# A change to a kernel

A Trainium2 kernel in Tile. Each change is traced through the code before it is run; then its result is given, and at the end why.

## The inputs

From the reference program:

~~~python
kernel_name = 'mk_prb_d1_jaxref_r4_309c20'
def setup_inputs(seed: int=0):
    np.random.seed(seed)
    _w = jnp.asarray
    def _L0_attn_setup():
        import jax, jax.numpy as jnp
        import numpy as np
        B, T, C = (8, 256, 512)
        def wkv(time_decay, time_first, k, v):
            w = -jnp.exp(time_decay)
            u = time_first
            b, t, c = k.shape
            k_t = jnp.transpose(k, (1, 0, 2))
            v_t = jnp.transpose(v, (1, 0, 2))
            def step(carry, kv):
                p, q, o = carry
                kt, vt = kv
                no = jnp.maximum(o, u + kt)
                A = jnp.exp(o - no)
                Bc = jnp.exp(u + kt - no)
                y = (A * p + Bc * vt) / (A * q + Bc)
                no2 = jnp.maximum(w + o, kt)
                A2 = jnp.exp(w + o - no2)
                B2 = jnp.exp(kt - no2)
                return ((A2 * p + B2 * vt, A2 * q + B2, no2), y)
            init = (jnp.zeros((b, c), k.dtype), jnp.zeros((b, c), k.dtype), jnp.full((b, c), -1e+38, k.dtype))
            _, y = jax.lax.scan(step, init, (k_t, v_t))
            return jnp.transpose(y, (1, 0, 2))
        key = jax.random.key(seed)
        k1, k2, k3, k4, k5 = jax.random.split(key, 5)
        x = jax.random.normal(k1, (B, T, C), dtype=jnp.float32)
        W_rvk = jax.random.normal(k2, (3 * C, C), dtype=jnp.float32) / np.sqrt(C).astype(np.float32)
        W_out = jax.random.normal(k3, (C, C), dtype=jnp.float32) / np.sqrt(C).astype(np.float32)
        time_decay = jax.random.normal(k4, (C,), dtype=jnp.float32) * 0.1
        time_first = jax.random.normal(k5, (C,), dtype=jnp.float32) * 0.1
        return {'x': x, 'W_rvk': W_rvk, 'W_out': W_out, 'time_decay': time_decay, 'time_first': time_first}
    _L0_attn_in = _L0_attn_setup()
    def _L0_ffn_setup():
        import jax, jax.numpy as jnp
        import numpy as np
        B, S, H = (2, 512, 512)
        INTER = 256
        N_ROUTED = 8
        ZERO = 4
        TOTAL = N_ROUTED + ZERO
        TOP_K = 2
        SCALE = 1.5
        key = jax.random.key(seed)
        k0, k1, k2, k3, k4, k5 = jax.random.split(key, 6)
        w = 0.02
        return {'hidden_states': jax.random.normal(k0, (B, S, H), jnp.float32), 'classifier_w': jax.random.normal(k1, (TOTAL, H), jnp.float32) * w, 'e_score_correction_bias': jax.random.normal(k2, (TOTAL,), jnp.float32) * w, 'gate_w': jax.random.normal(k3, (N_ROUTED, INTER, H), jnp.float32) * w, 'up_w': jax.random.normal(k4, (N_ROUTED, INTER, H), jnp.float32) * w, 'down_w': jax.random.normal(k5, (N_ROUTED, H, INTER), jnp.float32) * w}
    _L0_ffn_in = _L0_ffn_setup()
    _d = {'L0_attn_x': _L0_attn_in['x'], 'L0_attn_W_rvk': _L0_attn_in['W_rvk'], 'L0_attn_W_out': _L0_attn_in['W_out'], 'L0_attn_time_decay': _L0_attn_in['time_decay'], 'L0_attn_time_first': _L0_attn_in['time_first'], 'L0_ffn_classifier_w': _L0_ffn_in['classifier_w'], 'L0_ffn_e_score_correction_bias': _L0_ffn_in['e_score_correction_bias'], 'L0_ffn_gate_w': _L0_ffn_in['gate_w'], 'L0_ffn_up_w': _L0_ffn_in['up_w'], 'L0_ffn_down_w': _L0_ffn_in['down_w']}
    _x0 = _d['L0_attn_x']
    _d['L0_attn_x'] = jax.random.normal(jax.random.fold_in(jax.random.key(seed), 1), (1, 2048, 512), dtype=_x0.dtype)
    del _x0
    return _d
~~~

## The kernel

This version passes the check below. Parts that the changes do not touch are left out, as marked.

~~~python
from contextlib import ExitStack
import numpy as np
import concourse.bass as bass
import concourse.tile as tile
from concourse import mybir
from concourse._compat import with_exitstack
from concourse.masks import make_identity, make_upper_triangular
F32 = mybir.dt.float32
BF16 = mybir.dt.bfloat16
I32 = mybir.dt.int32
U16 = mybir.dt.uint16
AF = mybir.ActivationFunctionType
ALU = mybir.AluOpType
AX = mybir.AxisListType
SP = mybir.EngineType.SP
P = 128
T = 2048
C = 512
CC = C // P
TB = 512
NTB = T // TB
NJ = TB // P
NT = T // P
E = 8
ET = 12
INTER = 256
IC = INTER // P
SCALE = 1.5
EPS = 1e-5
LOW = -3.0e38
O_INIT = -1.0e38
MIXED = 2
GROUP = 32
TILES = 23
MIXED_AT = (3, 7)
MAX_TILES = 40
FAR = 8192.0
NV = 5
HALF = TB // 2
QW = 32
@with_exitstack
def layer(ctx: ExitStack, tc: tile.TileContext, x, w_rvk, w_out, decay, first, cls, ebias, gu, down, out):
    nc = tc.nc
    def pool(name, bufs, **kw):
        return ctx.enter_context(tc.tile_pool(name=name, bufs=bufs, **kw))
    const = pool("const", 1)
    keep = pool("keep", 1)
    xyp = pool("xy", 5)
    ewp = pool("ew", 3)
    gathered = pool("gathered", 3)
    rows = pool("rows", 3)
    basep = pool("base", 3)
    small = pool("small", 2)
    kvp = pool("kv", 5)
    erp = pool("er", 6)
    sump = pool("sums", 1)
    five = pool("five", 2)
    dram = pool("dram", 1, space=bass.MemoryType.DRAM)
    psum = dict(space=bass.MemoryType.PSUM)
    ps_o = pool("ps_o", 2, **psum)
    early = ExitStack()
    ps_mm, ps_gu, ps_tr = (
        early.enter_context(tc.tile_pool(name=name, bufs=2, **psum)) for name in ("ps_mm", "ps_gu", "ps_tr")
    )
    banks = {}
    def change_banks():
        early.close()
        for name, n in (("gu", 1), ("p2", 1), ("p1", 2), ("p3", 1), ("pr", 1)):
            banks[name] = pool(f"ps_{name}", n, **psum)
    def bank(name, label, shape=(TB,)):
        return banks[name].tile([P, *shape], F32, tag=name, name=label)
    routing = ExitStack()
    rp = routing.enter_context(tc.tile_pool(name="route", bufs=1))
    xs = dram.tile([T, C], F32, tag="xs", name="xs")
    xt = {}
    def load_x(b):
        if b < 3:
            t = ewp.tile([P, NJ, C], F32, tag="gw", name=f"x{b}")
        else:
            t = xyp.tile([P, NJ, C], F32, tag="xy", name=f"x{b}")
        for j in range(NJ):
            i = b * NJ + j
            nc.sync.dma_start(t[:, j, :], x[i * P : (i + 1) * P, :])
            xt[i] = t[:, j, :]
    wrvk_sb = {}
    def load_w(n):
        wrvk_sb[n] = keep.tile([P, CC, C], F32, tag=f"wrvk{n}", name=f"wrvk{n}")
        nc.sync.dma_start(wrvk_sb[n], w_rvk[n])
    load_x(0)
    load_w(0)
    cls_sb = const.tile([P, CC, QW], F32, tag="cls", name="cls_sb")
    nc.sync.dma_start(cls_sb, cls)
    load_x(1)
    load_x(2)
    load_x(3)
    load_w(2)
    load_w(1)
    bias_sb = const.tile([P, ET], F32, tag="bias", name="bias_sb")
    nc.sync.dma_start(bias_sb, ebias.partition_broadcast(P))
    wdec = const.tile([P, CC], F32, tag="wdec", name="wdec")
    nc.sync.dma_start(wdec, decay)
    first_sb = const.tile([P, CC], F32, tag="first", name="first_sb")
    nc.sync.dma_start(first_sb, first)
    wout_sb = keep.tile([P, CC, C], F32, tag="wout", name="wout_sb")
    nc.sync.dma_start(wout_sb, w_out)
    def store_xn(b):
        for j in range(NJ):
            i = b * NJ + j
            nc.sync.dma_start(xs[i * P : (i + 1) * P, :], xt[i])
    ones = const.tile([P, P], BF16, tag="ones", name="ones")
    nc.vector.memset(ones, 1.0)
    blank = basep.tile([P, C], F32, tag="base", name="blank")
    nc.gpsimd.memset(blank, 0.0)
    def begin_output():
        nc.gpsimd.tensor_copy(spare[:, 1:2], mx[:, 0:1])
        for b in range(NTB):
            bs = slice(b * TB, (b + 1) * TB)
            nc.gpsimd.dma_start(out[bs, :], x[bs, :])
        nc.gpsimd.dma_start(out[T:, :], blank)
    ident = const.tile([P, P], F32, tag="ident", name="ident")
    make_identity(nc, ident)
    eps_sb = const.tile([P, 2], F32, tag="eps", name="eps_sb")
    nc.gpsimd.memset(eps_sb[:, 0:1], EPS)
    halves = const.tile([P, 2, ET], F32, tag="halves", name="halves")
    by_half = ident.rearrange("p (t c e) -> p t c e", t=2, c=2)
    nc.gpsimd.tensor_add(halves, by_half[:, :, 0, :ET], by_half[:, :, 1, :ET])
    before = const.tile([P, P], BF16, tag="before", name="before")
    make_upper_triangular(nc, before, 1.0, diag=False)
    rank = const.tile([P, ET], F32, tag="rank", name="rank")
    for n in range(ET):
        nc.gpsimd.memset(rank[:, n : n + 1], float(ET - n))
    def iota(shape, pattern, cm, tag, dt, base=0):
        i32 = rp.tile([P, *shape], I32, tag=f"{tag}_i", name=f"{tag}_i")
        nc.gpsimd.iota(i32, pattern=pattern, base=base, channel_multiplier=cm)
        t = const.tile([P, *shape], dt, tag=tag, name=tag)
        nc.gpsimd.tensor_copy(t, i32)
        return t
# ... lines 138 to 145 left out
    vals = rp.tile([P, 2, NT // 2, NV, 2], BF16, tag="vals", name="vals")
# ... lines 147 to 150 left out
    one8 = rp.tile([P, E], F32, tag="one8", name="one8")
    nc.gpsimd.memset(one8, 1.0)
    hotb = rp.tile([P, NT + 1, E], BF16, tag="hotb", name="hotb")
    nc.gpsimd.memset(hotb[:, NT, :], 0.0)
    state = []
    for c in range(CC):
        s = const.tile([P, 5], F32, tag=f"state{c}", name=f"state{c}")
# ... lines 158 to 161 left out
    mv = const.tile([P, NT, 2], F32, tag="mv", name="mv")
    rstd = const.tile([P, NT], F32, tag="rstd", name="rstd")
    shift = const.tile([P, NT], F32, tag="shift", name="shift")
    xnT = {}
    pl = ps_o.tile([P, NT, ET], F32, tag="o", name="pl")
    def norm(b, js=range(NJ)):
        n = len(js)
        at = slice(b * NJ + js[0], b * NJ + js[0] + n)
        tag = f"{b}_{js[0]}"
        for j in js:
            i = b * NJ + j
            st = small.tile([P, 6], F32, tag="st", name=f"st{i}")
# ... lines 174 to 176 left out
        ve = small.tile([P, n], F32, tag="ve", name=f"ve{tag}")
        nc.vector.tensor_scalar_add(ve, var, EPS)
        sd = small.tile([P, n], F32, tag="sd", name=f"sd{tag}")
        nc.scalar.activation(sd, var, AF.Sqrt, bias=eps_sb[:, 0:1])
        r0 = small.tile([P, n], F32, tag="r0", name=f"r0{tag}")
        nc.vector.reciprocal(r0, sd)
        sq = small.tile([P, n], F32, tag="sq", name=f"sq{tag}")
# ... lines 184 to 197 left out
    def turn_block(b, js=range(NJ)):
        if js[0] == 0:
            xnT[b] = xyp.tile([P, CC, TB], F32, tag="xy", name=f"xnT{b}")
        cols = slice(js[0] * P, (js[-1] + 1) * P)
        for c in range(CC):
            if c % 2 == 0:
                pt = ps_tr.tile([P, TB], F32, tag="tr", name=f"pt{b}_{c}_{js[0]}")
            else:
                pt = ps_gu.tile([P, TB], F32, tag="gu", name=f"pt{b}_{c}_{js[0]}")
            for j in js:
                nc.tensor.transpose(pt[:, j * P : (j + 1) * P], xt[b * NJ + j][:, c * P : (c + 1) * P], ident)
            nc.scalar.copy(xnT[b][:, c, cols], pt[:, cols])
    first_r = {}
    def half_r(c, h):
        if h == 0:
            first_r[c] = ps_mm.tile([P, TB], F32, tag="mm", name=f"pr0_{c}")
# ... lines 214 to 223 left out
        if h == 1:
            kvr[0, c, "r"] = erp.tile([P, TB], F32, tag="r", name=f"r0_{c}")
            nc.scalar.copy(kvr[0, c, "r"], first_r[c])
    lgs = {}
    def logits(b):
        lg = ps_tr.tile([P, HALF], F32, tag="tr", name=f"lg{b}")
# ... lines 230 to 240 left out
        lgs[b] = rows.tile([P, HALF], F32, tag="rb", name=f"lgs{b}")
        nc.scalar.copy(lgs[b], lg)
    def add_halves(b):
        block = pl[:, b * NJ : (b + 1) * NJ, :].rearrange("p (t j) e -> p t j e", t=2)
        for j in range(2):
            nc.tensor.matmul(
                block[:, :, j, :], lgs[b][:, j * P : (j + 1) * P], halves, start=True, stop=True
            )
    yT, kvr = {}, {}
    def project_r(b, c):
        n = f"{b}_{c}"
        ps = ps_mm.tile([P, TB], F32, tag="mm", name=f"pr{n}")
        for k in range(CC):
            nc.tensor.matmul(
                ps,
                wrvk_sb[0][:, k, c * P : (c + 1) * P],
                xnT[b][:, k, :],
                start=(k == 0),
                stop=(k == CC - 1),
            )
            if k < CC - 1:
                yield
        kvr[b, c, "r"] = erp.tile([P, TB], F32, tag="r", name=f"r{n}")
        nc.scalar.copy(kvr[b, c, "r"], ps)
        yield
    def scan(b, c):
        n = f"{b}_{c}"
        s = state[c]
        w, cf = wdec[:, c : c + 1], cfac[:, c : c + 1]
        k = kvr[b, c, "k"]
        if c == 0:
            yT[b] = xyp.tile([P, CC, TB], F32, tag="xy", name=f"yT{b}")
        obv = wk1.tile([P, 5, TB + 1], F32, tag="obv", name=f"obv{n}")
        nc.vector.tensor_copy(obv[:, :, 0:1], s.unsqueeze(2))
        o, bs, bvs = (obv[:, m, 0:TB] for m in range(3))
        o2, b2, bv, sq, sp = (obv[:, m, 1 : TB + 1] for m in range(5))
        nc.vector.tensor_tensor_scan(o2, w.to_broadcast([P, TB]), k, s[:, 0:1], ALU.add, ALU.max)
        a2 = wk1.tile([P, TB], F32, tag="a2", name=f"a2{n}")
        nc.vector.scalar_tensor_tensor(a2, o, w, k, ALU.add, ALU.subtract)
        yield
        nc.scalar.activation(b2, a2, AF.Relu)
        nc.scalar.activation(a2, a2, AF.Relu, scale=-1.0)
        nc.scalar.activation(b2, b2, AF.Exp, scale=-1.0)
        nc.scalar.activation(a2, a2, AF.Exp, scale=-1.0)
        yield
        v = kvr[b, c, "v"]
        nc.vector.tensor_mul(bv, b2, v)
        nc.vector.tensor_tensor_scan(sq, bs, a2, s[:, 3:4], ALU.add, ALU.mult)
        nc.vector.tensor_tensor_scan(sp, bvs, a2, s[:, 4:5], ALU.add, ALU.mult)
        er = kvr[b, c, "r"]
        nc.scalar.activation(er, er, AF.Exp, scale=-1.0)
        num = yT[b][:, c, :]
        nc.vector.scalar_tensor_tensor(a2, b2, cf, sq, ALU.mult, ALU.add)
        nc.vector.scalar_tensor_tensor(er, er, 1.0, a2, ALU.add, ALU.mult)
        nc.vector.scalar_tensor_tensor(num, bv, cf, sp, ALU.mult, ALU.add)
        yield
        if b + 1 < NTB:
            nc.scalar.copy(s.unsqueeze(2), obv[:, :, TB : TB + 1])
        def divide(h):
            hs = slice(h * HALF, (h + 1) * HALF)
            nc.vector.reciprocal(er[:, hs], er[:, hs])
            if h == 1:
                nc.vector.tensor_mul(num, num, er)
        for h in range(2):
            divisions.append(lambda h=h: divide(h))
            if (b, c) in units[-3:]:
                divide_some(len(divisions))
                yield
    divisions = []
    def divide_some(n):
        for _ in range(min(n, len(divisions))):
            divisions.pop(0)()
    wsum = {}
    left, owed = {}, []
    def weights(m, k):
        return wrvk_sb[m][:, 2 * k : 2 * k + 2, :]
    def sum_weights():
        for n in (2, 3, 4):
            wsum[n] = sump.tile([P, 2, C], F32, tag=f"T{n}", name=f"T{n}")
        nc.vector.tensor_sub(wsum[3], weights(1, 1), weights(1, 0))
        nc.vector.tensor_add(wsum[2], wsum[3], weights(2, 0))
        nc.vector.tensor_sub(wsum[4], weights(2, 1), wsum[2])
    def sum_first_weights():
        wsum[1] = weights(1, 0)
        nc.vector.tensor_sub(wsum[1], weights(1, 0), weights(2, 0))
    rsum = {}
    def r_weights(k, n):
        both = wrvk_sb[0][:, 2 * k : 2 * k + 2, :].rearrange("p k (q w n) -> p k q w n", q=2, w=2)
        return both[:, :, :, 1 - n, :]
    def sum_r_weights(first):
        def new(n):
            t = sump.tile([P, TB], F32, tag=f"R{n}", name=f"R{n}")
            rsum[n] = t.rearrange("p (k q n) -> p k q n", k=2, q=2)
        if first:
            new(3)
            rsum[1] = r_weights(0, 1)
            nc.vector.tensor_sub(rsum[3], r_weights(1, 1), r_weights(0, 1))
            nc.vector.tensor_sub(rsum[1], r_weights(0, 1), r_weights(0, 0))
        else:
            new(2)
            new(4)
            nc.vector.tensor_add(rsum[2], rsum[3], r_weights(0, 0))
            nc.vector.tensor_sub(rsum[4], r_weights(1, 0), rsum[2])
    def part(b, k, t):
        return xnT[b][:, 2 * k : 2 * k + 2, t * HALF : (t + 1) * HALF]
    def sum_tokens(b, n):
        S = {}
        if b in left:
            S = left[b]
        left[b] = S
        S[n] = sump.tile([P, 2, HALF], F32, tag=f"S{n}", name=f"S{n}_{b}")
        if n == 1:
            nc.vector.tensor_add(S[1], part(b, 0, 1), part(b, 1, 1))
        elif n == 2:
            nc.vector.tensor_sub(S[2], S[1], part(b, 0, 0))
        elif n == 3:
            nc.vector.tensor_sub(S[3], part(b, 0, 0), part(b, 0, 1))
        else:
            nc.vector.tensor_sub(S[4], part(b, 1, 0), S[2])
    def factors(b, n):
        return {
            1: lambda: (part(b, 0, 0), weights(2, 0)),
            2: lambda: (part(b, 1, 0), weights(2, 1)),
            3: lambda: (left[b][4], weights(1, 1)),
            4: lambda: (part(b, 1, 1), wsum[4]),
            5: lambda: (left[b][1], wsum[1]),
            6: lambda: (left[b][2], wsum[2]),
            7: lambda: (left[b][3], wsum[3]),
        }[n]()
    def r_factors(b, n):
        w = {
            1: lambda: r_weights(0, 0),
            2: lambda: r_weights(1, 0),
            3: lambda: r_weights(1, 1),
            4: lambda: rsum[4],
            5: lambda: rsum[1],
            6: lambda: rsum[2],
            7: lambda: rsum[3],
        }[n]()
        return factors(b, n)[0], w
    def sevens(b, c, with_r):
        n = f"{b}_{c}"
        t, ps = {}, {}
        def place(pool_, name, c_, role):
            t[role] = kvr[b, c_, name] = pool_.tile([P, TB], F32, tag=name, name=f"{name}{b}_{c_}")
            return t[role]
        def at(m):
            which = {2: "p2", 3: "p3", 5: "p3"}.get(m, "p1")
            if with_r and which != "p2":
                ps.setdefault("pr", None)
                if ps["pr"] is None:
                    ps["pr"] = bank("pr", f"pr{n}")
                h = which == "p3"
                return ps["pr"][:, h * HALF : (h + 1) * HALF]
            if m in (1, 2, 5) and not banks:
                pool_, tag = {"p1": (ps_mm, "mm"), "p2": (ps_gu, "gu"), "p3": (ps_tr, "tr")}[which]
                ps[which] = pool_.tile([P, TB], F32, tag=tag, name=f"{which}_{n}")
            elif m in (1, 2, 5):
                ps[which] = bank(which, f"{which}{'r' if with_r else ''}_{n}")
            return ps[which][:, :HALF]
        def multiply(m):
            dst = at(m)
            if with_r:
                a, w = r_factors(b, m)
                rows_ = lambda k: w[:, k, c // 2, :]
            else:
                a, w = factors(b, m)
                rows_ = lambda k: w[:, k, c * P : (c + 1) * P]
            first = m in (1, 2) or (m == 5 and not with_r)
            for k in range(2):
                nc.tensor.matmul(
                    dst,
                    rows_(k),
                    a[:, k, :],
                    start=(first and k == 0),
                    stop=(k == 1),
                    skip_group_check=True,
                )
            return dst
        def next_sums(*ns):
            if c == CC - 1 and 0 < b < NTB - 1:
                for m in ns:
                    owe(lambda m=m: sum_tokens(b + 1, m))
        pool_, k_at, v_at = (erp, ("r", c + 1), ("r", c)) if with_r else (kvp, ("k", c), ("v", c))
        def m1():
            src = multiply(1)
            nc.scalar.copy(place(pool_, *k_at, "k")[:, :HALF], src)
        def m6():
            src = multiply(6)
            nc.scalar.copy(place(pool_, *v_at, "v")[:, :HALF], src)
        def m5():
            src = multiply(5)
            if (b, c) in ((0, 2), (0, 3)):
                t["more"] = sump.tile([P, TB], F32, tag=f"R{2 * c - 2}", name=f"more{n}")
            else:
                t["more"] = five.tile([P, TB], F32, tag="more", name=f"more{'r' if with_r else ''}{n}")
            nc.scalar.copy(t["more"][:, HALF:], src)
        def m2():
            src = multiply(2)
            owe(lambda: nc.vector.tensor_add(t["k"][:, :HALF], t["k"][:, :HALF], src))
        def m7():
            src = multiply(7)
            nc.scalar.copy(t["v"][:, HALF:], src)
        def m4():
            src = multiply(4)
            nc.scalar.copy(t["k"][:, HALF:], src)
        def m3():
            src = multiply(3)
            nc.scalar.copy(t["more"][:, :HALF], src)
            owe(lambda: nc.vector.tensor_add(t["v"], t["v"], t["more"]))
        return {1: m1, 2: m2, 3: m3, 4: m4, 5: m5, 6: m6, 7: m7}, next_sums
    def first_pair(c, order):
        A, _ = sevens(0, c, False)
        B, _ = sevens(0, c + 1, False)
        for name in order.split():
            {"A": A, "B": B}[name[0]][int(name[1])]()
            yield
    def pair(b, c):
        A, _ = sevens(b, c, False)
        B, next_sums = sevens(b, c + 1, False)
        R, _ = sevens(b, c, True)
        order = "A1 A5 R1 A6 A2 R5 A7 A3 R6 A4 B1 R2 B5 B6 R7 B3 B7 R3 B2 B4 R4".split()
        done = set()
        for name in order:
            while owed and owed[0][0] <= clock[0]:
                owed.pop(0)[1]()
            {"A": A, "B": B, "R": R}[name[0]][int(name[1])]()
            done.add(name)
            for m, users in ((1, "B5 R5"), (2, "B6 R6"), (3, "B7 R7"), (4, "B3 R3")):
                if name in users and set(users.split()) <= done:
                    next_sums(m)
            clock[0] += 1
            yield
    clock = [0]
    def owe(work):
        owed.append((clock[0] + 2, work))
    def emit_owed(force=False):
        while owed and (force or not head):
            owed.pop(0)[1]()
    head = True
    units = [(b, c) for b in range(NTB) for c in range(CC)]
    def whole(gen):
        for _ in gen:
            pass
    def all_products():
        for c in (2, 3):
            yield from project_r(0, c)
        yield from first_pair(0, "A1 B1 A2 A6 B6 B2 A7 B7 A5 B5 A4 B4 A3 B3")
        yield from first_pair(2, "A1 B1 A5 A6 B6 B5 A7 B7 A3 A4 B4 B3 A2 B2")
        change_banks()
        for b in range(1, NTB):
            for c in range(0, CC, 2):
                yield from pair(b, c)
        emit_owed()
    products = all_products()
    def fill(n):
        for _ in range(n):
            next(products, None)
    def emit(n, at=0):
        for _ in range(n):
            owed.pop(at)[1]()
    manual = ExitStack()
    manual.enter_context(tc.manual_schedule())
    warm = ps_mm.tile([P, TB], F32, tag="mm", name="warm")
    for _ in range(20):
        nc.tensor.matmul(
            warm, ones, ones.unsqueeze(1).to_broadcast([P, TB // P, P]), start=True, stop=True
        )
    early_js, late_js = range(NJ // 2), range(NJ // 2, NJ)
    norm(0, early_js)
    turn_block(0, early_js)
    norm(0, late_js)
    half_r(0, 0)
    half_r(1, 0)
    turn_block(0, late_js)
    for b in range(NTB):
        if b + 1 < NTB:
            norm(b + 1)
        else:
            sum_weights()
            for n in range(1, 5):
                sum_tokens(0, n)
        if b == 0:
            half_r(0, 1)
        else:
            fill(1)
        logits(b)
        if b == 0:
            half_r(1, 1)
        fill(1)
        if b + 1 < NTB:
            turn_block(b + 1)
        add_halves(b)
    def wide(tag, n=1):
        shape = [P, NT, ET] if n == 1 else [P, n, NT, ET]
        return rp.tile(shape, F32, tag=tag, name=tag)
    def narrow(tag):
        return rp.tile([P, NT], F32, tag=tag, name=tag)
    def per_expert(a):
        return a.unsqueeze(2).to_broadcast([P, NT, ET])
    def per_tile(a, n=ET):
        return a.unsqueeze(1).to_broadcast([P, NT, n])
# ... lines 543 to 547 left out
    nc.scalar.activation(wdec, wdec, AF.Exp)
    begin_output()
    sm = narrow("sm")
    nc.vector.tensor_reduce(sm, probs, AX.X, ALU.add)
    nc.vector.reciprocal(sm, sm)
    nc.vector.tensor_tensor(probs, probs, per_expert(sm), ALU.mult)
    biased = wide("biased")
    nc.vector.tensor_tensor(biased, probs, per_tile(bias_sb), ALU.add)
    hot = wide("hot", 2)
    def best(n):
        top = narrow("top")
        nc.vector.tensor_reduce(top, biased, AX.X, ALU.max)
        h = hot[:, n]
        nc.vector.tensor_tensor(h, biased, per_expert(top), ALU.is_equal)
        nc.vector.tensor_tensor(h, h, per_tile(rank), ALU.mult)
        at = narrow("at")
        nc.vector.tensor_reduce(at, h, AX.X, ALU.max)
        nc.vector.tensor_tensor(h, h, per_expert(at), ALU.is_equal)
    best(0)
    nc.vector.scalar_tensor_tensor(biased, hot[:, 0], LOW, biased, ALU.mult, ALU.add)
    best(1)
    nc.vector.tensor_add(hotb[:, :NT, :], hot[:, 0, :, :E], hot[:, 1, :, :E])
    fill(9)
    pc = ps_o.tile([P, NT + 1, E], F32, tag="o", name="pc")
    nc.tensor.matmul(
        pc, ones, hotb[:, NT, :].unsqueeze(1).to_broadcast([P, NT + 1, E]), start=True, stop=False
    )
    for j in range(NT):
        nc.tensor.matmul(
            pc[:, j + 1 :, :],
            ones,
            hotb[:, j, :].unsqueeze(1).to_broadcast([P, NT - j, E]),
            start=False,
            stop=False,
        )
    nc.tensor.matmul(pc, before, hotb, start=False, stop=True)
    hot8 = rp.tile([P, 2, NT, E], F32, tag="hot8", name="hot8")
    nc.vector.tensor_copy(hot8, hot[:, :, :, :E])
    real = rp.tile([P, 2, NT], F32, tag="real", name="real")
    nc.vector.tensor_reduce(real, hot8, AX.X, ALU.add)
    far = rp.tile([P, 2, NT], F32, tag="far", name="far")
    nc.vector.tensor_scalar(far, real, -FAR, FAR, ALU.mult, ALU.add)
    nc.vector.tensor_tensor(hot, hot, probs.unsqueeze(1).to_broadcast([P, 2, NT, ET]), ALU.mult)
    wts = rp.tile([P, 2, NT], F32, tag="wts", name="wts")
    nc.vector.tensor_reduce(wts, hot[:, :, :, :E], AX.X, ALU.add)
    nc.vector.tensor_scalar_mul(wts, wts, 0.5 * SCALE)
    pairs = wts.rearrange("p m (j a) -> p m j a", a=2)
    for n in range(3):
        nc.vector.tensor_copy(vals[:, :, :, 2 + n, :], pairs)
        if n < 2:
            nc.vector.tensor_sub(pairs, pairs, vals[:, :, :, 2 + n, :])
    def narrow8(tag, dt=F32):
        return rp.tile([P, E], dt, tag=tag, name=tag)
    sum_first_weights()
    up_i = narrow8("up_i", I32)
    nc.vector.tensor_scalar(up_i, pc[:, NT, :], GROUP - 1.0, 0.0, ALU.add, ALU.max)
    split_i = const.tile([P, 2, E], I32, tag="split_i", name="split_i")
    nc.vector.tensor_single_scalar(split_i[:, 0, :], up_i, 2 * T - P, ALU.bitwise_and)
    nc.vector.tensor_single_scalar(split_i[:, 1, :], up_i, P - GROUP, ALU.bitwise_and)
    split = rp.tile([P, 2, E], F32, tag="split", name="split")
    nc.vector.tensor_copy(split, split_i)
    whole_places, rest_places = split[:, 0, :], split[:, 1, :]
    single = narrow8("single")
    nc.vector.tensor_single_scalar(single, rest_places, float(GROUP), ALU.is_equal)
    turns = const.tile([P, 2, E], F32, tag="turns", name="turns")
    taken = const.tile([P, 2, E], F32, tag="taken", name="taken")
    nc.vector.tensor_tensor_scan(turns[:, 1, :], one8, single, 0.0, ALU.mult, ALU.add)
    nc.vector.scalar_tensor_tensor(taken[:, 1, :], turns[:, 1, :], float(MIXED), single, ALU.is_le, ALU.mult)
    cand = narrow8("cand")
    nc.vector.scalar_tensor_tensor(cand, rest_places, 0.0, taken[:, 1, :], ALU.is_gt, ALU.subtract)
    nc.vector.tensor_tensor_scan(turns[:, 0, :], one8, cand, 0.0, ALU.mult, ALU.add)
    nc.vector.scalar_tensor_tensor(taken[:, 0, :], turns[:, 0, :], float(MIXED), cand, ALU.is_le, ALU.mult)
    need = narrow8("need")
    nc.vector.tensor_sub(need, cand, taken[:, 0, :])
    nc.vector.scalar_tensor_tensor(need, need, float(P), whole_places, ALU.mult, ALU.add)
    ends = narrow8("ends")
    nc.vector.tensor_tensor_scan(ends, one8, need, float(MIXED * P), ALU.mult, ALU.add)
    base = narrow8("base")
    nc.vector.tensor_sub(base, ends, need)
    pos = rp.tile([P, NT, E], F32, tag="pos", name="pos")
    nc.vector.tensor_tensor(pos, pc[:, :NT, :], per_tile(base, E), ALU.add)
    there = rp.tile([P, 2, E], F32, tag="there", name="there")
    nc.vector.scalar_tensor_tensor(there[:, 0, :], turns[:, 0, :], -1.0, taken[:, 0, :], ALU.add, ALU.mult)
    nc.vector.scalar_tensor_tensor(
        there[:, 1, :], turns[:, 1, :], -GROUP / P, taken[:, 1, :], ALU.add, ALU.mult
# ... lines 633 to 636 left out
    here = narrow8("here")
    nc.vector.tensor_add(here, whole_places, base)
    nc.vector.tensor_mul(here, here, mixed)
    nc.vector.scalar_tensor_tensor(here, there[:, 0, :], float(P), here, ALU.mult, ALU.subtract)
    moved = rp.tile([P, NT, E], F32, tag="moved", name="moved")
# ... lines 642 to 644 left out
    picked = rp.tile([P, 2, NT, E], F32, tag="picked", name="picked")
# ... lines 646 to 648 left out
    slot = rp.tile([P, 2, NT], F32, tag="slot", name="slot")
    nc.vector.tensor_reduce(slot, picked, AX.X, ALU.add)
    slot_i = const.tile([P, 2, NT], I32, tag="slot_i", name="slot_i")
    nc.vector.tensor_copy(slot_i, slot)
    low_i = rp.tile([P, 2, NT], I32, tag="low_i", name="low_i")
    nc.vector.tensor_single_scalar(low_i, slot_i, P - 1, ALU.bitwise_and)
    low = rp.tile([P, 2, NT], BF16, tag="low", name="low")
    nc.vector.tensor_copy(low, low_i)
    high_b = rp.tile([P, 2, NT], BF16, tag="high_b", name="high_b")
    nc.vector.tensor_sub(far, far, low)
    nc.vector.tensor_add(high_b, far, slot)
    def place_tiles():
        later = rp.tile([P, MAX_TILES, E - 1], F32, tag="later", name="later")
        nc.vector.tensor_tensor(
            later,
            tiles_f.unsqueeze(2).to_broadcast([P, MAX_TILES, E - 1]),
            ends[:, : E - 1].unsqueeze(1).to_broadcast([P, MAX_TILES, E - 1]),
            ALU.is_ge,
        )
        which = rp.tile([P, MAX_TILES + 1], F32, tag="which", name="which")
        nc.vector.tensor_reduce(which[:, :MAX_TILES], later, AX.X, ALU.add)
        nc.vector.tensor_scalar_mul(which[:, MAX_TILES:], ends[:, E - 1 :], 1.0 / P)
        which_i = const.tile([P, MAX_TILES + 1], I32, tag="which_i", name="which_i")
        nc.vector.tensor_copy(which_i, which)
        return which_i
    NK = 2 * NT
    pi = ps_o.tile([P, NV, MAX_TILES], F32, tag="o", name="pi")
    fill(16)
    H = NT // 2
    def in_pairs(a, m):
        return a[:, m].rearrange("p (j a) -> p j a", a=2)
    tok0 = ewp.tile([P, H, NV, MAX_TILES, 2], BF16, tag="gw", name="tok0")
    tok1 = ewp.tile([P, H, NV, MAX_TILES, 2], BF16, tag="gw", name="tok1")
    lowhot = ewp.tile([P, NK // 2, P, 2], BF16, tag="gw", name="lowhot")
    for m, tok in enumerate((tok0, tok1)):
        ks = slice(m * H, (m + 1) * H)
        nc.vector.tensor_tensor(
            lowhot[:, ks],
            lane.unsqueeze(1).to_broadcast([P, H, P, 2]),
            in_pairs(low, m).unsqueeze(2).to_broadcast([P, H, P, 2]),
            ALU.is_equal,
        )
        hh = rp.tile([P, H, MAX_TILES, 2], BF16, tag="hh", name=f"hh{m}")
        nc.vector.tensor_tensor(
            hh,
            tiles128.unsqueeze(1).to_broadcast([P, H, MAX_TILES, 2]),
            in_pairs(high_b, m).unsqueeze(2).to_broadcast([P, H, MAX_TILES, 2]),
            ALU.is_equal,
        )
        nc.vector.tensor_tensor(
            tok,
            hh.unsqueeze(2).to_broadcast([P, H, NV, MAX_TILES, 2]),
            vals[:, m].unsqueeze(3).to_broadcast([P, H, NV, MAX_TILES, 2]),
            ALU.mult,
        )
        for j in range(NT):
            k = m * NT + j
            nc.tensor.matmul(
                pi,
                lowhot[:, k // 2, :, k % 2],
                tok[:, j // 2, :, :, j % 2],
                start=(k == 0),
                stop=(k == NK - 1),
            )
        if m == 0:
            fill(2)
    which_i = place_tiles()
    emit(2)
    nc.vector.tensor_scalar_mul(wdec, wdec, -1.0)
    cfac = const.tile([P, CC], F32, tag="cfac", name="cfac")
    nc.vector.tensor_add(cfac, first_sb, wdec)
    nc.scalar.activation(cfac, cfac, AF.Exp)
    zero = rp.tile([P, 2, NT], F32, tag="zero", name="zero")
    nc.vector.tensor_reduce(zero, hot[:, :, :, E:], AX.X, ALU.add)
    zw = const.tile([P, NT], F32, tag="zw", name="zw")
    nc.vector.tensor_add(zw, zero[:, 0], zero[:, 1])
    nc.vector.tensor_scalar_mul(zw, zw, SCALE)
    pis = rp.tile([P, NV, MAX_TILES], F32, tag="pis", name="pis")
    nc.vector.tensor_copy(pis, pi)
    token = const.tile([P, MAX_TILES], F32, tag="token", name="token")
    nc.vector.scalar_tensor_tensor(token, pis[:, 0], float(P), pis[:, 1], ALU.mult, ALU.add)
    token_i = const.tile([P, MAX_TILES], I32, tag="token_i", name="token_i")
    nc.vector.tensor_scalar(token_i, token, -float(P), 0.0, ALU.add, ALU.max)
    empty = const.tile([P, MAX_TILES], F32, tag="empty", name="empty")
    nc.vector.tensor_scalar(empty, token, float(P), spare[:, 0:1], ALU.is_lt, ALU.mult)
    to_i = const.tile([P, MAX_TILES], I32, tag="to_i", name="to_i")
    nc.vector.scalar_tensor_tensor(to_i, token, -float(P), empty, ALU.add, ALU.add)
    wplace = const.tile([P, MAX_TILES], F32, tag="wplace", name="wplace")
    nc.vector.tensor_add(wplace, pis[:, 3], pis[:, 4])
    nc.vector.tensor_add(wplace, wplace, pis[:, 2])
    def mixed_tiles():
        nonlocal late_i, owner_i
        late = const.tile([P, 1 + MIXED], F32, tag="late", name="late")
        nc.vector.tensor_single_scalar(late[:, 0:1], tok_p, float(P - GROUP), ALU.is_ge)
        nc.vector.tensor_add(late[:, 1:], token[:, :MIXED], empty[:, :MIXED])
        nc.vector.tensor_scalar(late[:, 1:], late[:, 1:], spare[:, 0:1], late[:, 0:1], ALU.subtract, ALU.mult)
        late_i = const.tile([P, MIXED], I32, tag="late_i", name="late_i")
        nc.vector.tensor_scalar(late_i, late[:, 1:], spare[:, 0:1], -float(P), ALU.add, ALU.add)
        turn8 = const.tile([P, 2, E], F32, tag="turn8", name="turn8")
        nc.vector.tensor_mul(turn8, turns, taken)
        owns = const.tile([P, MIXED, 2, E], F32, tag="owns", name="owns")
        nc.vector.tensor_tensor(
            owns,
            turn8.unsqueeze(1).to_broadcast([P, MIXED, 2, E]),
            number.unsqueeze(2).unsqueeze(3).to_broadcast([P, MIXED, 2, E]),
            ALU.is_equal,
        )
        nc.vector.tensor_tensor(
            owns, owns, expert.unsqueeze(1).unsqueeze(2).to_broadcast([P, MIXED, 2, E]), ALU.mult
        )
        owner = const.tile([P, MIXED, 2], F32, tag="owner", name="owner")
        nc.vector.tensor_reduce(owner, owns, AX.X, ALU.add)
        owner_i = const.tile([P, MIXED, 2], I32, tag="owner_i", name="owner_i")
        nc.vector.tensor_copy(owner_i, owner)
    late_i = owner_i = None
    st = {}
    seq = list(range(MIXED, TILES))
    for m, at in enumerate(MIXED_AT):
        seq.insert(at, m)
    def column(i):
        return seq[i] if i < TILES else 0
    def is_mixed(i):
        return i < TILES and seq[i] < MIXED
    parts = [(i, h) for i in range(TILES) for h in range(1 + is_mixed(i))]
    ahead = [sum(p[0] < i for p in parts) for i in range(TILES + 1)]
    def gather(i, token=token_i):
        xg = gathered.tile([P, C], F32, tag="xg", name=f"xg{i}")
        nc.gpsimd.indirect_dma_start(
            out=xg,
            out_offset=None,
            in_=xs,
            in_offset=bass.IndirectOffsetOnAxis(ap=token[:, column(i) : column(i) + 1], axis=0),
        )
        st.setdefault(i, {"w": [], "e": [], "d": []})["xg"] = xg
    def fetch(i, h=0, which=None):
# ... lines 784 to 793 left out
        w = ewp.tile([P, CC, 2 * INTER], F32, tag="gw", name=f"gw{i}_{h}")
        nc.sync.dma_start(w, gu[bass.ds(e, 1)].rearrange("o p c n -> p (o c) n"))
        s = st.setdefault(i, {"w": [], "e": [], "d": []})
        s["w"].append(w)
        s["e"].append(e)
    def fetch_down(i, h=0):
        d = ewp.tile([P, IC, C], F32, tag="dw", name=f"dw{i}_{h}")
        nc.sync.dma_start(d, down[bass.ds(st[i]["e"][h], 1)].rearrange("o p c n -> p (o c) n"))
        st[i]["d"].append(d)
    fetched = {"w": 0, "d": 0}
    def fetch_parts(what, i):
        while fetched[what] < min(ahead[i] + 3, len(parts)):
            (fetch if what == "w" else fetch_down)(*parts[fetched[what]])
            fetched[what] += 1
    def product(i, out_, lhs, rhs, c, last):
        if not is_mixed(i):
            nc.tensor.matmul(out_, lhs[:, c, :], rhs[0][:, c, :], start=(c == 0), stop=(c == last))
            return
# ... lines 812 to 821 left out
    def turn(i):
        pt = bank("gu", f"px{i}", (CC, P))
        for c in range(CC):
            nc.tensor.transpose(pt[:, c, :], st[i]["xg"][:, c * P : (c + 1) * P], ident)
        xgT = wk1.tile([P, CC, P], F32, tag="xgT", name=f"xgT{i}")
        nc.scalar.copy(xgT, pt)
        st[i]["xgT"] = xgT
    def flip(i):
        xp = wk1.tile([P, 2, C], U16, tag="xp", name=f"xp{i}")
        nc.scalar.copy(xp, st[i]["xg"].bitcast(U16).rearrange("p (c h) -> p h c", h=2))
        xq = ex_p.tile([P, 2 * CC, P], U16, tag="xq", name=f"xq{i}")
        nc.sync.dma_start_transpose(xq, xp.rearrange("p h c -> p (h c)"))
        st[i]["xq"] = xq
    def unite(i):
        xgT = wk1.tile([P, CC, P], F32, tag="xgT", name=f"xgT{i}")
        nc.scalar.copy(
            xgT.bitcast(U16).rearrange("p c (t h) -> p c t h", h=2),
            st[i]["xq"].rearrange("p (h c) t -> p c t h", h=2),
        )
        st[i]["xgT"] = xgT
    def up(i, cs):
        if 0 in cs:
            st[i]["pg"] = bank("gu", f"pg{i}", (2, INTER))
        pg = st[i]["pg"]
        xgT, w = st[i]["xgT"], st[i]["w"]
# ... lines 847 to 859 left out
    def activate(i):
        pg = st[i]["pg"]
        act = ex_p.tile([P, INTER], F32, tag="act", name=f"act{i}")
        nc.scalar.activation(act, pg[:, 0, :], AF.Tanh, scale=0.5)
        nc.vector.scalar_tensor_tensor(act, act, 1.0, pg[:, 0, :], ALU.add, ALU.mult)
        nc.vector.tensor_mul(act, act, pg[:, 1, :])
        st[i]["act"] = act
        if not is_mixed(i):
            st[i]["actT"] = act.rearrange("p (c t) -> p c t", c=IC)
    def turn_act(i):
        pt = ps_o.tile([P, IC, P], F32, tag="o", name=f"pa{i}")
        for c in range(IC):
            nc.tensor.transpose(pt[:, c, :], st[i]["act"][:, c * P : (c + 1) * P], ident)
        actT = wk1.tile([P, IC, P], F32, tag="actT", name=f"actT{i}")
        nc.scalar.copy(actT, pt)
        st[i]["actT"] = actT
    def finish(i, weight=wplace, to=to_i):
        po = ps_o.tile([P, C], F32, tag="o", name=f"po{i}")
        for c in range(IC):
            product(i, po, st[i]["actT"], st[i]["d"], c, IC - 1)
        yo = rows.tile([P, C], F32, tag="rb", name=f"yo{i}")
        nc.scalar.activation(yo, po, AF.Identity, scale=weight[:, column(i) : column(i) + 1])
        k = column(i)
        def scatter(ps, index):
            nc.gpsimd.indirect_dma_start(
                out=out,
                out_offset=bass.IndirectOffsetOnAxis(ap=index, axis=0),
                in_=yo[ps],
                in_offset=None,
                compute_op=ALU.add,
            )
# ... lines 891 to 896 left out
    held = []
    def scatter_held():
        while held:
            held.pop()()
    def first_half(i, n):
        fetch_parts("w", i)
        up(i, (0, 1))
        if i > 0 and is_mixed(i - 1):
            turn_act(i - 1)
        up(i, (2, 3))
        divide_some(2)
        activate(i)
        if i + 4 < n:
            gather(i + 4)
        scatter_held()
    def second_half(i, n):
        if i + 1 < n:
            unite(i + 1)
        if i + 2 < n:
            flip(i + 2)
        if i > 0:
            finish(i - 1)
        fetch_parts("d", i)
    xrows, orows, added = {}, {}, []
    def read_xn(b, js=range(NJ)):
        if b >= NTB - 2:
            t = ewp.tile([P, NJ, C], F32, tag="gw", name=f"xrows{b}")
        for j in js:
            i = b * NJ + j
            if b >= NTB - 2:
                xrows[i] = t[:, j, :]
            else:
                xrows[i] = basep.tile([P, C], F32, tag="base", name=f"xrow{i}")
            nc.sync.dma_start(xrows[i], xs[i * P : (i + 1) * P, :])
    def read_out(b):
        t = xyp.tile([P, NJ, C], F32, tag="xy", name=f"orows{b}")
        for j in range(NJ):
            i = b * NJ + j
            orows[i] = t[:, j, :]
            nc.sync.dma_start(orows[i], out[i * P : (i + 1) * P, :])
            nc.vector.scalar_tensor_tensor(
                orows[i], xrows[i], zw[:, i : i + 1], orows[i], ALU.mult, ALU.add
            )
    def accumulate():
        for n in added:
            nc.gpsimd.dma_start(out[n * P : (n + 1) * P, :], xrows[n], accum_op=ALU.add)
        added.clear()
    def attention(b, js=range(NJ)):
        divide_some(len(divisions))
        for j in js:
            i = b * NJ + j
            if i >= (NTB - 2) * NJ - 2 and (j >= 2 if i in orows else j % 2 == 1):
                po = bank("p1", f"pw{i}")
            else:
                po = ps_o.tile([P, C], F32, tag="o", name=f"pw{i}")
            if i == NT - 1:
                for h, ph in enumerate((po, bank("p3", "pw_last"))):
                    hs = slice(h * C // 2, (h + 1) * C // 2)
                    for c in range(CC):
                        nc.tensor.matmul(
                            ph[:, : C // 2],
                            yT[b][:, c, j * P : (j + 1) * P],
                            wout_sb[:, c, hs],
                            start=(c == 0),
                            stop=(c == CC - 1),
                        )
                        yield
                    nc.vector.tensor_add(orows[i][:, hs], orows[i][:, hs], ph[:, : C // 2])
                    nc.sync.dma_start(out[i * P : (i + 1) * P, hs], orows[i][:, hs])
                continue
            for c in range(CC):
                nc.tensor.matmul(
                    po,
                    yT[b][:, c, j * P : (j + 1) * P],
                    wout_sb[:, c, :],
                    start=(c == 0),
                    stop=(c == CC - 1),
                )
                yield
            if i in orows:
                nc.vector.tensor_add(orows[i], orows[i], po)
                nc.sync.dma_start(out[i * P : (i + 1) * P, :], orows[i])
            else:
                nc.vector.scalar_tensor_tensor(
                    xrows[i], xrows[i], zw[:, i : i + 1], po, ALU.mult, ALU.add
                )
                added.append(i)
                if j % 2 == 1 and i < (NTB - 2) * NJ - 2:
                    accumulate()
    routing.close()
    wk1 = pool("wk1", 1)
    ex_p = pool("exp", 2)
    gather(0)
    gather(1)
    which_late = const.tile([P, 1], I32, tag="which_late", name="which_late")
    nc.gpsimd.tensor_copy(which_late[0:1, :], which_i[0:1, column(1) : column(1) + 1])
    gather(2)
    fetch(0)
    fetch(1, 0, which_late[0:1, 0:1])
    for i in range(2):
        fetch_down(i)
        fetched["w"] += 1
        fetched["d"] += 1
    fill(3)
    sum_tokens(1, 1)
    emit(1)
    sum_tokens(1, 2)
    emit(1)
    sum_r_weights(True)
    sum_tokens(1, 3)
    emit(2)
    sum_tokens(1, 4)
    sum_r_weights(False)
    emit(2)
    mixed_tiles()
    head = False
    fill(9)
    turn(0)
    flip(1)
    stages = [scan(*u) for u in units]
    DONE = 7 + 9 + 16 + 2 + 12
    STEPS = 2 * CC + 7 * CC + 21 * (len(units) - CC) // 2
    UNIT = 16.5
    after = {10: (0, 0), 12: (0, 1), 16: (0, 2), 18: (0, 3), 26: (1, 0), 28: (1, 1), 35: (1, 2), 36: (1, 3)}
    groups = -(-(STEPS - DONE) // CC) + len(after)
    total = groups * 3.43 + TILES * 5.2
    table = []
    def plan(at, what, *args):
        table.append((at, iter([(what, *args)]) if callable(what) else what))
    for at in (-1, 3, 5, 10, 11.5):
        plan(at, stages[0])
    for u in range(1, len(units)):
        for at in (0, 5, 7.5, 12, 14):
            plan((u - 1) * UNIT + 10.5 + at, stages[u])
    plan(3, gather, 3)
    one = total / groups / CC
    for m in range(groups):
        if m in after:
            b, j = after[m]
            group = attention(b, [j])
            plan(CC * m * one - 16, read_xn, b, [j])
            plan(CC * (m + 1) * one + 1, group)
        else:
            group = products
        for k in range(CC):
            plan((CC * m + k) * one, group)
    last = max(set(range(groups)) - set(after))
    plan(CC * (last + 1) * one + 1, products)
    spread = (total - 12) / TILES
    for i in range(TILES):
        plan(4 + spread * i, first_half, i, TILES)
        plan(4 + spread * (i + 0.6), second_half, i, TILES)
    plan(6 + spread * (TILES - 1), read_xn, NTB - 2)
    plan(7 + spread * TILES, read_xn, NTB - 1)
    plan(3 + spread * TILES, finish, TILES - 1)
    for _, work in sorted(table, key=lambda entry: entry[0]):
        todo = next(work, None)
        if todo:
            todo[0](*todo[1:])
    whole(attention(NTB - 2))
    manual.close()
    count = nc.values_load(
        which_i[0:1, MAX_TILES : MAX_TILES + 1],
        min_val=0,
        max_val=MAX_TILES,
        skip_runtime_bounds_check_because="a sum of E counts of at most 16, with 4096 places in all",
    )
    with tc.If(count > TILES):
        with tc.For_i(TILES, MAX_TILES, 1) as i:
            cols = {}
            for name, a, dt in (
                ("which", which_i, I32), ("token", token_i, I32), ("to", to_i, I32), ("weight", wplace, F32)
            ):
                cols[name] = small.tile([P, 1], dt, tag=f"col_{name}", name=f"col_{name}")
                nc.vector.tensor_copy(cols[name], a[:, bass.ds(i, 1)])
            gather(TILES, cols["token"])
            fetch(TILES, 0, cols["which"][0:1, 0:1])
            fetch_down(TILES)
# ... lines 1075 to 1084 left out
):
    import concourse.bacc as bacc
    from concourse.bass_utils import run_bass_kernel_spmd
    def arr(a):
        return np.asarray(a)
    def rows(w):
        return arr(w).reshape(-1, CC, P).transpose(2, 1, 0)
    gate = arr(L0_ffn_gate_w).reshape(E, INTER, CC, P).transpose(0, 3, 2, 1)
    up = arr(L0_ffn_up_w).reshape(E, INTER, CC, P).transpose(0, 3, 2, 1)
    laid = {
# ... lines 1095 to 1100 left out
        "ebias": arr(L0_ffn_e_score_correction_bias),
        "gu": np.concatenate([gate, up], axis=3),
        "down": arr(L0_ffn_down_w).reshape(E, C, IC, P).transpose(0, 3, 2, 1),
    }
    nc = bacc.Bacc("TRN2", target_bir_lowering=False, num_devices=1, dynamic_dma_scratch_size=4096)
    arrays, args = {}, []
    for name, a in laid.items():
        a = np.ascontiguousarray(a)
        arrays[f"in_{name}_dram"] = a
        args.append(
            nc.dram_tensor(f"in_{name}_dram", a.shape, mybir.dt.from_np(a.dtype), kind="ExternalInput").ap()
        )
    args.append(nc.dram_tensor("out_0_dram", (T + P, C), F32, kind="ExternalOutput").ap())
# ... lines 1114 to 1118 left out
~~~

## The check

Each version is built for the chip and then run in the instruction-level simulator with its race detector on. The run must end, and the outputs must be finite and agree with the reference within bounds. A version can fail by a data race, a semaphore race, a deadlock, NaN or inf, wrong values, a read of memory that it has not written, or a refusal by the build. The simulator fills memory that was never written with NaN and refuses most reads of bytes that still belong to an earlier tile. Tile gives a tile its slot at its first write; tiles of one tag take their slots in the order in which the code first writes them, while other ready work may be reordered; a deadlock over slots is found when the kernel is built. The race detector takes semaphore waits and drains, with what follows from them, as order. Queue order serves between TensorE's matmuls and transposes, except in the row-tile case below; on another engine it does not order a compute instruction's write after an earlier compute instruction's read, whatever the distance. It also counts as data races, when nothing orders them, two engines on one PSUM bank and 32-partition quadrant, reads included; two matmuls from different row tiles of one tiling mode into one bank and quadrant; and two Pool instructions in which different Q7 cores both read or both write the same 16 partitions, the cores being counted from each operand's start partition. A wait on an engine's compute instruction covers its earlier compute instructions. Most reads of SBUF or PSUM bytes last written under another tensor's name are refused, padding included.

## Change 1, to the kernel above

~~~diff
--- before.py
+++ after.py
@@ -65,7 +65,7 @@
     banks = {}
     def change_banks():
         early.close()
-        for name, n in (("gu", 1), ("p2", 1), ("p1", 2), ("p3", 1), ("pr", 1)):
+        for name, n in (("p1", 2), ("pr", 1), ("p2", 1), ("p3", 1), ("gu", 1)):
             banks[name] = pool(f"ps_{name}", n, **psum)
     def bank(name, label, shape=(TB,)):
         return banks[name].tile([P, *shape], F32, tag=name, name=label)
@@ -431,7 +431,7 @@
         def m5():
             src = multiply(5)
             if (b, c) in ((0, 2), (0, 3)):
-                t["more"] = sump.tile([P, TB], F32, tag=f"R{2 * c - 2}", name=f"more{n}")
+                t["more"] = basep.tile([P, TB], F32, tag="base", name=f"more{n}")
             else:
                 t["more"] = five.tile([P, TB], F32, tag="more", name=f"more{'r' if with_r else ''}{n}")
             nc.scalar.copy(t["more"][:, HALF:], src)
@@ -449,20 +449,22 @@
             nc.scalar.copy(t["more"][:, :HALF], src)
             owe(lambda: nc.vector.tensor_add(t["v"], t["v"], t["more"]))
         return {1: m1, 2: m2, 3: m3, 4: m4, 5: m5, 6: m6, 7: m7}, next_sums
-    def first_pair(c, order):
-        A, _ = sevens(0, c, False)
-        B, _ = sevens(0, c + 1, False)
+    def first_four():
+        steps = {name: sevens(0, c, False)[0] for c, name in enumerate("ABCD")}
+        order = "A1 B1 A2 A6 B6 B2 A7 B7 A4 B4 C2 C1 D1 A5 D2 B5 C6 D6 A3 C7 B3 D7 C5 D5 C4 D4 C3 D3"
         for name in order.split():
-            {"A": A, "B": B}[name[0]][int(name[1])]()
+            steps[name[0]][int(name[1])]()
             yield
     def pair(b, c):
         A, _ = sevens(b, c, False)
         B, next_sums = sevens(b, c + 1, False)
         R, _ = sevens(b, c, True)
         order = "A1 A5 R1 A6 A2 R5 A7 A3 R6 A4 B1 R2 B5 B6 R7 B3 B7 R3 B2 B4 R4".split()
+        if (b, c) == (1, 0):
+            order = "A1 R1 B1 A2 A5 A6 B6 A3 A7 B7 B5 A4 B2 R6 B4 R5 R7 B3 R2 R3 R4".split()
         done = set()
         for name in order:
-            while owed and owed[0][0] <= clock[0]:
+            while not head and owed and owed[0][0] <= clock[0]:
                 owed.pop(0)[1]()
             {"A": A, "B": B, "R": R}[name[0]][int(name[1])]()
             done.add(name)
@@ -485,8 +487,7 @@
     def all_products():
         for c in (2, 3):
             yield from project_r(0, c)
-        yield from first_pair(0, "A1 B1 A2 A6 B6 B2 A7 B7 A5 B5 A4 B4 A3 B3")
-        yield from first_pair(2, "A1 B1 A5 A6 B6 B5 A7 B7 A3 A4 B4 B3 A2 B2")
+        yield from first_four()
         change_banks()
         for b in range(1, NTB):
             for c in range(0, CC, 2):
@@ -587,6 +588,7 @@
     nc.vector.tensor_reduce(real, hot8, AX.X, ALU.add)
     far = rp.tile([P, 2, NT], F32, tag="far", name="far")
     nc.vector.tensor_scalar(far, real, -FAR, FAR, ALU.mult, ALU.add)
+    emit(2)
     nc.vector.tensor_tensor(hot, hot, probs.unsqueeze(1).to_broadcast([P, 2, NT, ET]), ALU.mult)
     wts = rp.tile([P, 2, NT], F32, tag="wts", name="wts")
     nc.vector.tensor_reduce(wts, hot[:, :, :, :E], AX.X, ALU.add)
@@ -713,7 +715,7 @@
         if m == 0:
             fill(2)
     which_i = place_tiles()
-    emit(2)
+    emit(4)
     nc.vector.tensor_scalar_mul(wdec, wdec, -1.0)
     cfac = const.tile([P, CC], F32, tag="cfac", name="cfac")
     nc.vector.tensor_add(cfac, first_sb, wdec)
@@ -997,20 +999,15 @@
         fetch_down(i)
         fetched["w"] += 1
         fetched["d"] += 1
-    fill(3)
-    sum_tokens(1, 1)
-    emit(1)
-    sum_tokens(1, 2)
-    emit(1)
+    fill(6)
+    for n in range(1, 5):
+        sum_tokens(1, n)
+    emit(2)
     sum_r_weights(True)
-    sum_tokens(1, 3)
-    emit(2)
-    sum_tokens(1, 4)
     sum_r_weights(False)
-    emit(2)
     mixed_tiles()
     head = False
-    fill(9)
+    fill(6)
     turn(0)
     flip(1)
     stages = [scan(*u) for u in units]
~~~

### Trace

1. The hunks, in order.
 - `change_banks`: the order of the pools gu, p2, p1, p3, pr becomes p1, pr, p2, p3, gu; still six banks.
 - `m5`: for units (0,2) and (0,3), `more` moves from `sump` tags R2 and R4 to `basep`, tag "base" (3 buffers).
 - `first_pair` twice becomes `first_four`, 28 steps over units A to D.
 - `pair(1, 0)` gets its own order, and its owed work is held while `head` is true.
 - `emit(2)` is added after `far`, and the `emit(2)` after `place_tiles` becomes `emit(4)`.
 - The end of the head: `fill(3)` and `fill(9)` become `fill(6)` and `fill(6)`. The sums and emits between them are regrouped.

2. Count of steps. `project_r` gives 4 steps for each of two units, 8 in all. The norm loop fills 1 + 2 + 2 + 2 = 7. `fill(9)` does step 8 and items 1 to 8 of `first_four`: A1 B1 A2 A6 B6 B2 A7 B7. `fill(16)` does items 9 to 24, ending with C5 D5. `fill(2)` does C4 D4. The new `fill(6)` does C3 D3, changes the banks, and does pair items 1 to 4: A1 R1 B1 A2. The second `fill(6)` does items 5 to 10: A5 A6 B6 A3 A7 B7. The total is 7+9+16+2+12 = 46, which equals `DONE`.

3. Is the arithmetic order still right? p1 must see 1, 6, 7, 4; p3 must see 5, 3. A, B, C and D in `first_four` all keep this, C2 before C1 being harmless because the owed lambda reads `t["k"]` only when emitted. In pair(1,0), A is 1 2 5 6 3 7 4, B is 1 6 7 5 2 4 3 and R is 1 6 5 7 2 3 4. R5 does not set start, but R1 cleared the bits of the "pr" bank, so R5 overwrites its half. M5 needs `wsum[1]`, made by `sum_first_weights()` after `fill(9)`; A5 is item 14. Values close.

4. Early PSUM slots, two per tag. "mm": C1 (item 12) follows A4 (9), D1 (13) follows B4 (10). "gu": C2 (11) needs the add owed by A2, emitted by the new `emit(2)`. "tr": C5 (23) follows A3 (19), D5 (24) follows B3 (21). All close.

5. Bank change. Are reads of the old banks still owed there? `emit(4)` pops C2, D2, A3 and B3. The C3 and D3 adds are still owed, but they read only `t["v"]` and `t["more"]`, in SBUF. The copies of C3 and D3 from PSUM are already in the code before `change_banks()`. The reordered pools therefore meet no unissued old reader.

6. `more` in `basep`: `[P, TB]` F32 has the size of the other [P, C] tiles. `blank` holds one of 3 slots, the two new tiles take the rest. Their adds are emitted by the later `emit(2)`, long before `read_xn` wants the slots. Closed. `five` has 2 slots: pair A5 takes the one freed by the A3 add of unit (0,0), popped in `emit(4)`.

7. The k tiles. `kvp = pool("kv", 5)`, and `m1` does `nc.scalar.copy(place(pool_, *k_at, "k")[:, :HALF], src)`, each a new tile of tag "k". Units (0,0) to (0,3) take four. Pair A1 takes the fifth. Pair B1, now item 3 and inside the first `fill(6)`, is the sixth. It needs the slot of `kvr[0, 0, "k"]`. Who releases that? Its last readers are `tensor_tensor_scan(o2, ..., k, ...)` and `scalar_tensor_tensor(a2, o, w, k, ...)` in `scan(0, 0)`, whose first stage comes from the table at -1, after the whole head. Before the change B1 was item 11, drawn at time 0, right after that stage.

8. Is a release later in the code enough? In the passing code the sixth v tile is B6, item 14, drawn at 3 × `one`. Groups are (162 − 46)/4 + 8 = 37, total is 126.91 + 119.6 = 246.51, so `one` is about 1.6656 and B6 falls at 4.997. The scan stage reading v(0,0) falls at 5, just after. So a wait for a later reader in code is tolerated, provided no cycle joins the queues. B1 alone is therefore not yet a failure; the cycle has to be looked for.

9. ScalarE queue after B1's copy: the copies of A5, A6, B6, A3, A7, B7, all emitted inside `tc.manual_schedule()`. Manual scheduling keeps ScalarE's code order, so A7's copy cannot run while B1's copy waits.

10. VectorE queue between B1 and scan(0,0). The `sum_tokens(1, n)`, `emit(2)`, weight sums and `mixed_tiles` need nothing behind B1's copy. After `head = False`, owed work is popped. A2 was done at clock 3, due 5, popped before A6: its add reads the k tile copied at A1, ahead of B1, so it can run. A3 is item 8, clock 7, due 9. Item 10, B7, starts at clock 9, so `while not head and owed and owed[0][0] <= clock[0]` pops it: `nc.vector.tensor_add(t["v"], t["v"], t["more"])`.

11. That add reads v of unit (1,0), written by the copies of A6 and A7, and `more`, written by A5 and A3. All four are behind B1's copy on ScalarE. The add stands ahead of the first stage of scan(0,0) on VectorE. The cycle: B1's copy waits for the slot of k(0,0); the slot waits for the scan; the scan stands behind the add; the add waits for A7's copy; that copy stands behind B1's.

12. k tiles of (0,1), (0,2), (0,3) have their last readers in later scans, and the fifth belongs to (1,0). None of the five is free. B6 in the head similarly wants a sixth v tile whose old reader is the third stage of scan(0,0), a second instance of the same fault. The "r" tag has 6 slots: four of block 0 and R1 make five, so it adds nothing.

13. Remaining slots: p2 goes A2, B2 (clock 12, add popped at B4), R2 (clock 18), fine; p3 goes A5 to A3, then B5, fine; p1 holds A and B in its two banks.

14. Weighing. Values, PSUM banks and the moved `more` close. The sixth k tile in the head closes a cycle between the ScalarE and VectorE orders, independent of timing, given that manual scheduling keeps each engine's code order. Left-out lines of `fetch`, `finish` and `norm` cannot free a k tile holding values that scan(0,0) still reads. The forecast is a deadlock over slots, found at the build.

Verdict before the run: it deadlocks (chance of passing: 6 in 100).

### Result

The version deadlocked.

~~~text
DeadlockException: Deadlock detected!
Tile xg3_1067 (needed by I-1070, InstDMACopy from kernel.py::778) is waiting for a slot of tag 'xg' of pool 'gathered' (bufs=3); all of that tag's slots are held by xg0_912, xg1_916, xg2_922.
Tile k1_1_977 (needed by I-978, InstTensorCopy from kernel.py::427) is waiting for a slot of tag 'k' of pool 'kv' (bufs=5); all of that tag's slots are held by k0_0_643, k0_1_648, k0_2_773, k0_3_778, k1_0_967.
If the tiles on a line above must be live at the same time, raise bufs= for their tag or give some of them another tag.
  line 1111, in kernel: with tile.TileContext(nc) as tc:
~~~

## Trying a fix

Step 7 found the fault and step 11 closed the cycle: k1_1_977, copied at line 427, is B1's sixth k tile; k0_0_643 to k1_0_967 hold five slots. xg3_1067 waits behind that jam. B1, B6 and B7 must leave the head; step 12's v shortage goes with them.

~~~diff
--- before.py
+++ after.py
@@ -462,5 +462,5 @@
         order = "A1 A5 R1 A6 A2 R5 A7 A3 R6 A4 B1 R2 B5 B6 R7 B3 B7 R3 B2 B4 R4".split()
         if (b, c) == (1, 0):
-            order = "A1 R1 B1 A2 A5 A6 B6 A3 A7 B7 B5 A4 B2 R6 B4 R5 R7 B3 R2 R3 R4".split()
+            order = "A1 R1 A2 A5 A6 R5 A7 A3 R6 A4 B1 R2 B5 B6 R7 B3 B7 R3 B2 B4 R4".split()
         done = set()
         for name in order:
@@ -1000,5 +1000,5 @@
         fetched["w"] += 1
         fetched["d"] += 1
-    fill(6)
+    fill(5)
     for n in range(1, 5):
         sum_tokens(1, n)
@@ -1008,5 +1008,5 @@
     mixed_tiles()
     head = False
-    fill(6)
+    fill(7)
     turn(0)
     flip(1)
~~~

The head draws A1 R1 A2, then A5 A6 R5 A7 A3 R6 A4 once the sums exist: five k, five v and six r tiles, all within their pools. DONE stays 46, and from B1 on the order is the earlier one. The A2 add precedes R2, the A3 add precedes B5. The remaining risk is a fault hidden by the deadlock, in the reordered banks or in `first_four`; both recount cleanly. Chance of passing: 88 in 100.

The patched version passed the check.

The run confirms the new order with `fill(5)` and `fill(7)`. B1 and B6 leave the head; the three edits were tested only together, and the patched version was not run on a chip. The patch cures the fault for the check. It gives up drawing B1, B6 and B7 in the head, and from B1 on the order is the one used before the change. That B1 "must leave the head" is more than the fault asks: by the printed code, a B1 drawn in the head behind A5, A6, A7 and A3 closes no such cycle, because the copies that the A3 add needs then stand ahead of B1's copy. That placement was not run. The regrouped sums, `first_four`, the moved `more` and the reordered banks stay.

## Why change 1 failed

The deciding rule comes from the code and the deadlock message: under `tc.manual_schedule()`, the last reader that releases a slot must not depend on the write that waits for the slot, through the engines' fixed orders and the data waits between them. Before the change, B1 was item 11 of the pair, drawn at time 0, after the first stage of scan(0,0) at -1, so the oldest k tile's last readers were already emitted.

On a chip. The build stops while the instructions are being ordered, so no program exists and nothing reaches a chip.

The trace in hindsight. Steps 7 to 11 decided it, and their counts hold. The result settles that the sixth k tile cannot get a slot. The message does not print the linking add, so that part of the cycle rests on the code. The xg3 line was not forecast; it is likely a consequence, since B6's matmul rewrites the half bank that B1's copy must read first, and turn(0), a reader of xg0, stands behind it on TensorE. The v shortage of step 12 is not in the message. In the patched version B6 is item 14, drawn at about 4.997, just before the scan stage at 5 that reads v, as in the kernel before the change; that wait for a later reader passed again. Step 14 set the left-out lines aside without guessing at them.

To carry over. When a reordering under manual scheduling moves a tile's first write earlier, count the live tiles of its tag at that point, then find where the oldest one's last reader is emitted. If that reader comes later, follow each engine's order between the two for work that needs anything behind the waiting write.
